# A change to a kernel

A Trainium2 kernel in raw Bass. Each change is traced through the code before it is run; then its result is given, and at the end why.

## The inputs

From the reference program:

~~~python
kernel_name = 'mk_rec_standalone_d1_rec_r8_3c8f42'
~~~

The reference program's inputs, by name, type and shape:

~~~text
r_dense: float32 [2048, 13]
r_sparse_idx: int32 [2048, 26]
L0_rec_emb: float32 [26, 12500, 64]
L0_rec_Wb0: float32 [13, 512]
L0_rec_bb0: float32 [512]
L0_rec_Wb1: float32 [512, 256]
L0_rec_bb1: float32 [256]
L0_rec_Wb2: float32 [256, 64]
L0_rec_bb2: float32 [64]
L0_rec_Wt0: float32 [415, 512]
L0_rec_bt0: float32 [512]
L0_rec_Wt1: float32 [512, 256]
L0_rec_bt1: float32 [256]
L0_rec_Wt2: float32 [256, 1]
L0_rec_bt2: float32 [1]
~~~

## The kernel

This version passes the check below. Parts that the changes do not touch are left out, as marked.

~~~python
from contextlib import ExitStack
import concourse.bass as bass
from concourse import mybir
import numpy as np
ALU = mybir.AluOpType
ACT = mybir.ActivationFunctionType
F32 = mybir.dt.float32
I32 = mybir.dt.int32
U8 = mybir.dt.uint8
P = 128
BATCH = 2048
TABLES = 26
VOCAB = 12500
DIM = 64
DENSE = 13
B0, B1 = 512, 256
T0, T1 = 512, 256
STEP = 2 * P
STEPS = BATCH // STEP
CHUNK = 4 * P
CHUNKS = BATCH // CHUNK
FIRST_CHUNKS = CHUNKS // 2
VECS = TABLES + 1
DSLOT = TABLES
SLOTS = 32
DELTAS = (VECS - 1) // 2
WRAP = VECS + DELTAS
PAIR_TILES = 3
PAIR_ROWS = DELTAS * VECS // PAIR_TILES
D_ROWS = DIM + 1
BOTTOM_LOADS = 7
RUNS = [(t, min(4, TABLES - t)) for t in range(0, TABLES, 4)]
NR = len(RUNS)
FETCHED = TABLES - 1
GATHERED = [min(n, FETCHED - t) for t, n in RUNS]
HEAD = 4
HEAD_COLS = 2 * RUNS[HEAD][0]
STEP_COLS = 2 * FETCHED
ROW_BYTES = 4 * DIM
PARTS = 4
PART = P // PARTS
HALF = 16
def top_row_order():
    order = np.full((PAIR_TILES + 1, P), DIM + DELTAS * VECS + 1, np.int64)
    for delta in range(1, DELTAS + 1):
        for i in range(VECS):
            j = (i + delta) % VECS
            hi, lo = max(i, j), min(i, j)
            tile, row = divmod((delta - 1) * VECS + i, PAIR_ROWS)
            order[tile, row] = DIM + hi * (hi - 1) // 2 + lo
    order[PAIR_TILES, 0:DIM] = np.arange(DIM)
    order[PAIR_TILES, DIM] = DIM + DELTAS * VECS
    return order
def build(nc, x, idx, fetch_idx, emb, wb0, bb0, wb1, bb1, wb2, bb2, wt0, wt1, bt1, wt2, bt2, out):
    emb_rows = emb.rearrange("t v d -> (t v) d")
    emb_bytes = emb.rearrange("t v d -> (t v d)").bitcast(U8)
    with ExitStack() as ctx:
        def sb(name, shape, dt=F32):
            return ctx.enter_context(nc.sbuf_tensor(name, shape, dt))
        def ps(name, shape):
            return ctx.enter_context(nc.psum_tensor(name, shape, F32))
        def sem(name):
            return ctx.enter_context(nc.semaphore(name))
        wb0_sb = sb("wb0_sb", [DENSE, B0])
        wb1_sb = sb("wb1_sb", [P, B0 // P, B1])
        wb2_sb = sb("wb2_sb", [P, B1 // P, DIM])
        wt0_sb = sb("wt0_sb", [P, PAIR_TILES + 1, T0])
        wt1_sb = sb("wt1_sb", [P, T0 // P, T1])
        bb0_sb = sb("bb0_sb", [P, B0 // P])
        bb1_sb = sb("bb1_sb", [P, B1 // P])
        bb2_sb = sb("bb2_sb", [DIM, 1])
        bt1_sb = sb("bt1_sb", [1, T1])
        wt2_sb = sb("wt2_sb", [P, T1])
        bt2_sb = sb("bt2_sb", [P, 1])
        ident = sb("ident", [P, P])
        ones = sb("ones", [P, P])
        idx_raw = sb("idx_raw", [P, STEPS * STEP_COLS], I32)
        idx_neg = sb("idx_neg", [P, STEPS * STEP_COLS], I32)
        idx_base = sb("idx_base", [P, STEPS * STEP_COLS], I32)
        idx_row = sb("idx_row", [P, STEPS * STEP_COLS], I32)
        idx_step = sb("idx_step", [P, STEP_COLS], I32)
        fetch_raw = sb("fetch_raw", [2 * PARTS, STEPS * PART], I32)
        fetch_neg = sb("fetch_neg", [2 * PARTS, STEPS * PART], I32)
# ... lines 84 to 89 left out
        d_t = sb("d_t", [D_ROWS, 2, P])
        rows = sb("rows", [P, TABLES, 2 * DIM])
        vecs_st = sb("vecs_st", [P, P, SLOTS])
        vecs_mv = sb("vecs_mv", [P, P, 2, VECS])
        gram_s = [sb(f"gram_s{u}", [P, WRAP * SLOTS]) for u in range(2)]
        feat = sb("feat", [P, 2, DELTAS * VECS])
        feat_t = sb("feat_t", [PAIR_ROWS, 2, PAIR_TILES, P])
        ht0_t = sb("ht0_t", [P, T0 // P, P])
        ht1_w = sb("ht1_w", [P, T1])
        logits = sb("logits", [P, 2 * STEPS])
        probs = sb("probs", [P, 2 * STEPS])
        ps_turn = [ps(f"ps_turn{b}", [P, 4, P]) for b in range(2)]
        ps_gram = ps("ps_gram", [P, 2, 512])
        ps_feat = [ps(f"ps_feat{u}", [P, 4, P]) for u in range(2)]
# ... lines 104 to 108 left out
        top_loaded = sem("top_loaded")
# ... lines 110 to 114 left out
        idx_done = sem("idx_done")
        head_staged = sem("head_staged")
        rest_staged = sem("rest_staged")
        gathers_begun = sem("gathers_begun")
        rows_landed = [sem(f"rows_landed{r}") for r in range(NR)]
        rows_landed_last = [[sem(f"rows_landed_last{h}_{r}") for r in range(NR)] for h in range(2)]
        rows_turned = sem("rows_turned")
        fetch_idx_loaded = sem("fetch_idx_loaded")
        fetch_done = sem("fetch_done")
        fetch_landed = [[[sem(f"fetch_landed{h}_{side}_{q}") for q in range(PARTS // 2)] for side in range(2)]
# ... lines 125 to 134 left out
        vecs_act = sem("vecs_act")
        vecs_dve = sem("vecs_dve")
        gram_summed = sem("gram_summed")
        gram_turned = sem("gram_turned")
        feat_packed = sem("feat_packed")
        feat_turned = sem("feat_turned")
        feat_moved = sem("feat_moved")
        t0_summed = sem("t0_summed")
# ... lines 143 to 151 left out
        def top_0_blocks(u, side):
            if side == 0:
                return ps_t0[:, 0:2 * P].rearrange("p (m c) -> p m c", m=2)
            return ps_feat[u][:, 0:2, :]
# ... lines 156 to 161 left out
                yield vecs_mv[part, :, h, first:first + n].rearrange("p c t -> p t c"), bank[part, 0:n, :]
        def unit_products(n):
            return ps_gram[:, :, 0:HALF * VECS].rearrange("p b (c v) -> p v b c", v=VECS)[:, 0:n]
        def turned_half(h, r):
            first, n = RUNS[r]
            part = slice(DIM * h, DIM * (h + 1))
            return (vecs_st[part, :, first:first + n].rearrange("p c t -> p t c"),
                    ps_turn[(h * NR + r) % 2][part, 0:n, :])
        def load_places(engine, h, q, i):
            _, places = nc.values_load_multi_w_load_instructions(
                fetch_at[h * PARTS + q:h * PARTS + q + 1, bass.ds(i * PART, PART)], engines=(engine,),
# ... lines 173 to 182 left out
        def _(sp):
            sp.dma_start(idx_raw[:, 0:STEP_COLS], idx[:, 0:STEP_COLS]).then_inc(idx_loaded, 16)
            sp.dma_start(fetch_raw[:, :], fetch_idx).then_inc(fetch_idx_loaded, 16)
            sp.dma_start(idx_raw[:, STEP_COLS:], idx[:, STEP_COLS:]).then_inc(idx_rest_loaded, 16)
            sp.dma_start(wb0_sb[:, :], wb0).then_inc(bottom_loaded, 16)
            sp.dma_start(wb1_sb[:, :, :], wb1.rearrange("(k p) n -> p k n", p=P)).then_inc(bottom_loaded, 16)
            sp.dma_start(wb2_sb[:, :, :], wb2.rearrange("(k p) n -> p k n", p=P)).then_inc(bottom_loaded, 16)
            sp.dma_start(wt0_sb[:, :, :], wt0.rearrange("k p n -> p k n")).then_inc(top_loaded, 16)
            sp.dma_start(wt1_sb[:, :, :], wt1.rearrange("(k p) n -> p k n", p=P)).then_inc(top_loaded, 16)
            sp.wait_ge(fetch_done, 4)
            with sp.Fori(0, STEPS // 2) as k:
                for side in range(2):
                    sp.wait_ge(fetched_moved, k * 2 + (side + 1))
                    for q in range(PARTS):
                        places = load_places(mybir.EngineType.SP, 0, q, k * 2 + side)
                        for j in range(PART):
                            sp.dma_start(landing(side, 0, q * PART + j), emb_bytes[bass.ds(places[j], ROW_BYTES)])\
                                .then_inc(fetch_landed[0][side][q // 2], 16)
            sp.wait_ge(probs_ready, 1)
            sp.dma_start(out.rearrange("(p n) -> p n", p=P), probs[:, :]).then_inc(out_stored, 16)
            sp.wait_ge(out_stored, 16)
        @block.gpsimd
        def _(pool):
            nc.gpsimd.iota(idx_base[:, :], [[0, STEPS], [VOCAB, FETCHED], [0, 2]], base=0,
                           channel_multiplier=0).then_inc(base_ready, 1)
            pool.wait_ge(filled, 1)
            nc.gpsimd.affine_select(out=ident[:, :], in_=ones[:, :], pattern=[[-1, P]], compare_op=ALU.is_equal,
# ... lines 210 to 213 left out
            def begin(i, staged, hi):
                pool.wait_ge(staged, i + 1)
                pool.wait_ge(rows_turned, i * NR + hi)
                pool.sem_inc(gathers_begun, 1)
            def gather(t, h, landed):
                c = 2 * t + h
                nc.gpsimd.indirect_dma_start(
                    rows[:, t, h * DIM:(h + 1) * DIM], None, emb_rows,
                    bass.IndirectOffsetOnAxis(idx_step[:, c:c + 1], 0)).then_inc(landed, 16)
# ... lines 223 to 227 left out
                        for t in range(first, first + GATHERED[r]):
                            for h in range(2):
                                gather(t, h, rows_landed[r])
            for h in range(2):
                for staged, lo, hi in parts:
                    if h == 0:
                        begin(STEPS - 1, staged, hi)
                    for r in range(lo, hi):
                        first = RUNS[r][0]
                        for t in range(first, first + GATHERED[r]):
                            gather(t, h, rows_landed_last[h][r])
        @block.tensor
        def _(pe):
            def bottom_0(c):
                for m in range(B0 // P):
                    nc.tensor.matmul(ps_b0[m], wb0_sb[:, m * P:(m + 1) * P], x_t[:, bass.ds(c * CHUNK, CHUNK)],
                                     start=True, stop=True).then_inc(b0_summed, 1)
            def bottom_12(c, last=False):
                pe.wait_ge(b0_relu, c + 1)
                for m in range(B1 // P):
                    for k in range(B0 // P):
                        summed = nc.tensor.matmul((ps_t0, ps_t1)[m][:, :], wb1_sb[:, k, m * P:(m + 1) * P],
                                                  hb0[:, k, :], start=(k == 0), stop=(k == B0 // P - 1))
                    summed.then_inc(b1_summed, 1)
                if not last:
                    bottom_0(c + 1)
                pe.wait_ge(b1_relu, c + 1)
                for k in range(B1 // P):
                    summed = nc.tensor.matmul(ps_b2, wb2_sb[:, k, :], hb1[:, k, :],
                                              start=(k == 0), stop=(k == B1 // P - 1))
                summed.then_inc(b2_summed, 1)
# ... lines 259 to 265 left out
                for j in range(n):
                    turned = nc.tensor.transpose(ps_turn[r % 2][:, j, :], rows[:, first + j, :], ident[:, :])
                turned.then_inc(rows_turned, 1)
            def turn_last(h, r):
                first, n = RUNS[r]
                k = h * NR + r
                pe.wait_ge(rows_landed_last[h][r], 16 * GATHERED[r])
                if r == NR - 1:
                    pe.wait_ge(fetched_moved, STEPS + 2)
                if k >= 2 and k % 2 == 0:
                    pe.wait_ge(vecs_act, k // 2)
                if k >= 2 and k % 2 == 1:
                    pe.wait_ge(vecs_dve, (STEPS - 1) * NR + k // 2)
                cols = DIM * (h + 1)
                for j in range(n):
                    turned = nc.tensor.transpose(ps_turn[k % 2][0:cols, j, :], rows[:, first + j, 0:cols], ident[:, :])
                turned.then_inc(rows_turned, 1)
            def gram(i, u):
                if u == 0:
                    pe.wait_ge(vecs_dve, (i + 1) * NR)
# ... lines 286 to 296 left out
                summed.then_inc(gram_summed, 1)
            def gram_last(h):
                i = STEPS - 1
                pe.wait_ge(vecs_act, (NR * (h + 1) + 1) // 2)
                pe.wait_ge(vecs_dve, i * NR + NR * (h + 1) // 2)
                if h == 0:
                    pe.wait_ge(d_placed, STEPS)
                else:
                    pe.wait_ge(gram_turned, i * 4 + 2)
                part = slice(DIM * h, DIM * (h + 1))
                for u in range(2):
                    for g in range(HALF):
                        for v in range(4):
                            c = 64 * u + 16 * v + g
                            summed = nc.tensor.matmul(
                                ps_gram[32 * v:32 * v + 32, u, g * VECS:(g + 1) * VECS],
                                vecs_st[part, c, :], vecs_st[part, c, 0:VECS],
                                start=True, stop=True, tile_position=(DIM * h, 32 * v))
                summed.then_inc(gram_summed, 1)
            def turn_feat(i, u):
                pe.wait_ge(feat_packed, i * 2 + u + 1)
                for k in range(PAIR_TILES):
                    turned = nc.tensor.transpose(ps_feat[u][0:PAIR_ROWS, k, :],
                                                 feat[:, u, k * PAIR_ROWS:(k + 1) * PAIR_ROWS], ident[:, :])
                turned.then_inc(feat_turned, 1)
            def top_0_d(i, u, m):
                if m == 0 and u == 0:
                    pe.wait_ge(d_copied, i + 1)
                if m == 0 and u == 1:
                    pe.wait_ge(t0_low, i * 2 + 1)
                nc.tensor.matmul(top_0_blocks(u, m // 2)[:, m % 2, :], wt0_sb[0:D_ROWS, PAIR_TILES, m * P:(m + 1) * P],
                                 d_t[:, u, :], start=True, stop=False)
            def top_0_pairs(i, u, m):
                for k in range(PAIR_TILES):
                    summed = nc.tensor.matmul(top_0_blocks(u, m // 2)[:, m % 2, :],
                                              wt0_sb[0:PAIR_ROWS, k, m * P:(m + 1) * P],
                                              feat_t[:, u, k, :], start=False, stop=(k == PAIR_TILES - 1))
                if m % 2 == 1:
                    summed.then_inc(t0_summed, 1)
            def top_0(i, u, blocks=range(T0 // P), begun=False):
                for m in blocks:
                    if m > 0 or not begun:
                        top_0_d(i, u, m)
                    if m == 0:
                        pe.wait_ge(feat_moved, i * 2 + u + 1)
                    top_0_pairs(i, u, m)
            def top_1_bias(i, u):
                if u == 1:
                    pe.wait_ge(logit_ready, i * 2 + 1)
                nc.tensor.matmul(ps_t1[:, 0:T1], ones[0:1, :], bt1_sb[:, :], start=True, stop=False)
            def top_1_sum(i, u):
                for k in range(T0 // P):
                    if k == 0:
                        pe.wait_ge(t0_low, i * 2 + u + 1)
                    if k == 2:
                        pe.wait_ge(t0_high, i * 2 + u + 1)
                    summed = nc.tensor.matmul(ps_t1[:, 0:T1], ht0_t[:, k, :], wt1_sb[:, k, :],
                                              start=False, stop=(k == T0 // P - 1))
                summed.then_inc(t1_summed, 1)
# ... lines 356 to 358 left out
            def first_step():
                for c in range(FIRST_CHUNKS, CHUNKS):
                    pe.wait_ge(d_ready, c)
                    turn(0, 2 * (c - FIRST_CHUNKS))
                    turn(0, 2 * (c - FIRST_CHUNKS) + 1)
                    bottom_12(c, last=(c == CHUNKS - 1))
                pe.wait_ge(d_ready, CHUNKS)
                for r in range(2 * (CHUNKS - FIRST_CHUNKS), NR):
                    turn(0, r)
                gram(0, 0)
                gram(0, 1)
                turn_feat(0, 0)
                turn_feat(0, 1)
            def land(i, turn_run):
                turn_run(0)
                top_0(i - 1, 0)
                turn_run(1)
                turn_run(2)
                top_1(i - 1, 0)
                top_0(i - 1, 1)
                turn_run(3)
                turn_run(4)
                top_1(i - 1, 1)
                turn_run(5)
                turn_run(6)
# ... lines 384 to 388 left out
                turn_feat(i, 1)
            def last_step():
                i = STEPS - 1
                land(i, lambda r: turn_last(0, r))
                gram_last(0)
                turn_last(1, 0)
                turn_feat(i, 0)
                for r in range(1, NR - 3):
                    turn_last(1, r)
                top_0(i, 0, blocks=range(0, 2))
                turn_last(1, NR - 3)
                top_0(i, 0, blocks=range(2, 4))
                top_1_bias(i, 0)
                turn_last(1, NR - 2)
                top_1_sum(i, 0)
                turn_last(1, NR - 1)
                gram_last(1)
                top_0_d(i, 1, 0)
                top_1_bias(i, 1)
                turn_feat(i, 1)
                top_0(i, 1, begun=True)
                top_1_sum(i, 1)
            pe.wait_ge(bottom_loaded, 16 * BOTTOM_LOADS)
            bottom_0(0)
            with pe.Fori(0, FIRST_CHUNKS) as c:
                bottom_12(c)
            pe.wait_ge(ident_ready, 1)
            first_step()
            pe.wait_ge(top_loaded, 16 * 5)
            with pe.Fori(1, STEPS - 1) as i:
                step(i)
            last_step()
        @block.scalar
        def _(act):
            def place_d_last():
                for h in range(2):
                    placed = nc.scalar.activation(vecs_st[DIM * h:DIM * (h + 1), :, DSLOT],
                                                  d_all[:, bass.ds((STEPS - 1) * STEP + h * P, P)], ACT.Copy)
                placed.then_inc(d_placed, 1)
            def spread_last(h, r):
                act.wait_ge(rows_turned, (STEPS + h) * NR + r + 1)
                nc.scalar.activation(*turned_half(h, r), ACT.Copy).then_inc(vecs_act, 1)
            def copy_d_last():
                d = d_all[:, bass.ds((STEPS - 1) * STEP, STEP)]
                for h in range(2):
                    copied = nc.scalar.activation(
                        d_t[0:DIM, h, :].rearrange("d (v u g) -> d v u g", v=4, u=2),
                        d[:, h * P:(h + 1) * P].rearrange("d (u v g) -> d v u g", u=2, v=4), ACT.Copy)
                copied.then_inc(d_copied, 1)
            def pack(i, u):
                act.wait_ge(gram_turned, i * 4 + 2 * u + 2)
                nc.scalar.activation(*unrolled_pairs(u), ACT.Copy).then_inc(feat_packed, 1)
            def move_feat(i, u):
                act.wait_ge(feat_turned, i * 2 + u + 1)
                nc.scalar.activation(feat_t[:, u, :, :], ps_feat[u][0:PAIR_ROWS, 0:PAIR_TILES, :],
                                     ACT.Copy).then_inc(feat_moved, 1)
            def relu_top(i, u):
                act.wait_ge(t0_summed, i * 4 + 2 * u + 1)
                nc.scalar.activation(ht0_t[:, 0:2, :], top_0_blocks(u, 0), ACT.Relu).then_inc(t0_low, 1)
            def last_step():
                i = STEPS - 1
                spread_last(0, 0)
                place_d_last()
                relu_top(i - 1, 0)
                spread_last(0, 2)
                relu_top(i - 1, 1)
                spread_last(0, 4)
                copy_d_last()
                spread_last(0, 6)
                pack(i, 0)
                move_feat(i, 0)
                spread_last(1, 1)
                spread_last(1, 3)
                relu_top(i, 0)
                spread_last(1, 5)
                pack(i, 1)
                move_feat(i, 1)
                relu_top(i, 1)
            act.dma_start(x_t[:, :], x).then_inc(bottom_loaded, 16)
            act.dma_start(bb0_sb[:, :], bb0).then_inc(bottom_loaded, 16)
            act.dma_start(bb1_sb[:, :], bb1).then_inc(bottom_loaded, 16)
# ... lines 470 to 484 left out
            act.wait_ge(d_ready, CHUNKS)
            act.wait_ge(pads_ready, 3)
            last_step()
            act.wait_ge(top_loaded, 16 * 5)
            act.wait_ge(logit_ready, 2 * STEPS)
            act.wait_ge(table_ready, 1)
            nc.scalar.activation(probs[:, :], logits[:, :], ACT.Sigmoid, bias=bt2_sb[:, 0:1]).then_inc(probs_ready, 1)
        @block.vector
        def _(dve):
# ... lines 494 to 498 left out
            def bottom_0(c):
                for m in range(B0 // P):
                    dve.wait_ge(b0_summed, c * 4 + m + 1)
                    moved = nc.vector.tensor_scalar(hb0[:, m, :], ps_b0[m], bb0_sb[:, m:m + 1], 0.0, ALU.add, ALU.max)
                moved.then_inc(b0_relu, 1)
            def bottom_12(c, last=False):
                for m in range(B1 // P):
                    dve.wait_ge(b1_summed, c * 2 + m + 1)
                    moved = nc.vector.tensor_scalar(hb1[:, m, :], (ps_t0, ps_t1)[m][:, :], bb1_sb[:, m:m + 1], 0.0,
                                                    ALU.add, ALU.max)
                moved.then_inc(b1_relu, 1)
                if not last:
                    bottom_0(c + 1)
                dve.wait_ge(b2_summed, c + 1)
                nc.vector.tensor_scalar(d_all[:, bass.ds(c * CHUNK, CHUNK)], ps_b2, bb2_sb[:, 0:1], 0.0,
                                        ALU.add, ALU.max).then_inc(d_ready, 1)
# ... lines 515 to 533 left out
                for to, source in turned_rows(r):
                    moved = nc.vector.tensor_copy(to, source)
                moved.then_inc(vecs_dve, 1)
            def spread_last(h, r):
                dve.wait_ge(rows_turned, (STEPS + h) * NR + r + 1)
                nc.vector.tensor_copy(*turned_half(h, r)).then_inc(vecs_dve, 1)
            def turn_gram(i, u):
                dve.wait_ge(gram_summed, i * 2 + u + 1)
                nc.vector.transpose(gram_s[u][:, 0:VECS * SLOTS], unit_products(VECS)).then_inc(gram_turned, 1)
                nc.vector.transpose(gram_s[u][:, VECS * SLOTS:WRAP * SLOTS], unit_products(DELTAS))\
                    .then_inc(gram_turned, 1)
            def pack(i, u):
                dve.wait_ge(gram_turned, i * 4 + 2 * u + 2)
                nc.vector.tensor_copy(*unrolled_pairs(u)).then_inc(feat_packed, 1)
            def move_feat(i, u):
                dve.wait_ge(feat_turned, i * 2 + u + 1)
                nc.vector.tensor_copy(feat_t[:, u, :, :], ps_feat[u][0:PAIR_ROWS, 0:PAIR_TILES, :])\
                    .then_inc(feat_moved, 1)
# ... lines 552 to 554 left out
            def relu_high(i, u):
                dve.wait_ge(t0_summed, i * 4 + 2 * u + 2)
                nc.vector.tensor_scalar(ht0_t[:, 2:4, :], top_0_blocks(u, 1), 0.0, None, ALU.max).then_inc(t0_high, 1)
            def logit(i, u):
                dve.wait_ge(t1_summed, i * 2 + u + 1)
                nc.vector.scalar_tensor_tensor(out=ht1_w[:, :], in0=ps_t1[:, 0:T1], scalar=0.0, in1=wt2_sb[:, :],
                                               op0=ALU.max, op1=ALU.mult,
                                               accum_out=logits[:, bass.ds(i * 2 + u, 1)]).then_inc(logit_ready, 1)
# ... lines 563 to 573 left out
            def first_step():
                dve.wait_ge(d_ready, FIRST_CHUNKS)
                spread(0, 0)
                spread(0, 1)
                place_d(0)
                copy_d(0)
                stage_head(0)
                for c in range(FIRST_CHUNKS, CHUNKS):
                    bottom_12(c, last=(c == CHUNKS - 1))
                    spread(0, 2 * (c - FIRST_CHUNKS) + 2)
                    spread(0, 2 * (c - FIRST_CHUNKS) + 3)
                move_fetched(0, 0, 1)
                stage_rest(0)
                spread(0, NR - 1)
                products(0)
# ... lines 589 to 607 left out
                products(i)
            def last_step():
                i = STEPS - 1
                spread_last(0, 1)
                relu_high(i - 1, 0)
                logit(i - 1, 0)
                spread_last(0, 3)
                relu_high(i - 1, 1)
                logit(i - 1, 1)
                move_fetched(i, i % 2, STEPS // 2)
                spread_last(0, 5)
                turn_gram(i, 0)
                spread_last(1, 0)
                spread_last(1, 2)
                spread_last(1, 4)
                relu_high(i, 0)
                spread_last(1, 6)
                logit(i, 0)
                turn_gram(i, 1)
                relu_high(i, 1)
                logit(i, 1)
            nc.vector.memset(ones[:, :], 1.0).then_inc(filled, 1)
            for n, (lo, hi) in enumerate(((0, STEP_COLS), (STEP_COLS, STEPS * STEP_COLS))):
                raw, neg = idx_raw[:, lo:hi], idx_neg[:, lo:hi]
                dve.wait_ge((idx_loaded, idx_rest_loaded)[n], 16)
                nc.vector.tensor_scalar(neg, raw, 0, VOCAB, ALU.is_lt, ALU.mult).then_inc(idx_done, 1)
                dve.wait_ge(idx_done, n * 3 + 1)
                nc.vector.scalar_tensor_tensor(out=raw, in0=raw, scalar=VOCAB - 1, in1=neg,
                                               op0=ALU.min, op1=ALU.add).then_inc(idx_done, 1)
                dve.wait_ge(idx_done, n * 3 + 2)
                if n == 0:
                    dve.wait_ge(base_ready, 1)
                    for to, staged, a, b in ((idx_step, head_staged, 0, HEAD_COLS), (idx_step, rest_staged, HEAD_COLS, hi)):
                        nc.vector.scalar_tensor_tensor(out=to[:, a:b], in0=raw[:, a:b], scalar=0, in1=idx_base[:, a:b],
# ... lines 642 to 659 left out
            bottom_0(0)
            with dve.Fori(0, FIRST_CHUNKS) as c:
                bottom_12(c)
            dve.wait_ge(top_loaded, 16 * 5)
            dve.wait_ge(pads_ready, 3)
            first_step()
            dve.wait_ge(d_ready, CHUNKS)
# ... lines 667 to 670 left out
def kernel(**inputs):
    import concourse.bacc as bacc
    from concourse.bass_utils import run_bass_kernel_spmd as run
    def get(name):
        return np.ascontiguousarray(inputs[name])
    wt0_rows = np.concatenate([get("L0_rec_Wt0"), get("L0_rec_bt0").reshape(1, T0),
                               np.zeros((1, T0), np.float32)])
    def by_step(a, axes, last_axes):
        most = a.reshape(4, 16, 2, STEPS, 2, -1).transpose(axes)
        last = a.reshape(4, 2, 16, STEPS, 2, -1).transpose(last_axes)
        at = axes.index(3)
        return np.concatenate([most.take(range(STEPS - 1), at), last.take([STEPS - 1], at)], at)
    idx = by_step(get("r_sparse_idx"), (4, 0, 1, 3, 5, 2), (1, 0, 2, 3, 5, 4)).reshape(P, STEPS, TABLES, 2)
    arrays = {
        "x": by_step(get("r_dense"), (5, 3, 2, 4, 0, 1), (5, 3, 4, 1, 0, 2)).reshape(DENSE, BATCH),
        "idx": np.ascontiguousarray(idx[:, :, 0:FETCHED, :]).reshape(P, STEPS * STEP_COLS),
        "fetch_idx": np.ascontiguousarray(idx[:, :, FETCHED, :].reshape(PARTS, PART, STEPS, 2).transpose(3, 0, 2, 1))
                       .reshape(2 * PARTS, STEPS * PART),
        "emb": get("L0_rec_emb"),
# ... lines 690 to 693 left out
        "wb2": get("L0_rec_Wb2"),
        "bb2": get("L0_rec_bb2").reshape(DIM, 1),
        "wt0": wt0_rows[top_row_order()],
        "wt1": get("L0_rec_Wt1"),
        "bt1": get("L0_rec_bt1").reshape(1, T1),
        "wt2": get("L0_rec_Wt2").reshape(T1),
        "bt2": get("L0_rec_bt2").reshape(1),
    }
    nc = bacc.Bacc("TRN2", target_bir_lowering=False, num_devices=1)
    args = [nc.dram_tensor("in_" + name, a.shape, mybir.dt.from_np(a.dtype), kind="ExternalInput").ap()
            for name, a in arrays.items()]
    out = nc.dram_tensor("out_0", (BATCH,), F32, kind="ExternalOutput").ap()
# ... lines 706 to 709 left out
~~~

## The check

Each version is built for the chip and then run in the instruction-level simulator with its race detector on. The run must end, and the outputs must be finite and agree with the reference within bounds. A version can fail by a data race, a semaphore race, a deadlock, NaN or inf, wrong values, a read of memory that it has not written, or a refusal by the build. The simulator fills memory that was never written with NaN and refuses most reads of bytes that still belong to an earlier tile.

## Change 1, to the kernel above

~~~diff
--- before.py
+++ after.py
@@ -40,6 +40,14 @@
 PARTS = 4
 PART = P // PARTS
 HALF = 16
+LATE = 4 * HEAD
+LATE_N = 8
+LATE_TILES = LATE_N // 4
+QUARTERS = 4
+LATE_RUNS = [(q, 0, LATE_TILES) for q in range(QUARTERS - 1)] + [(QUARTERS - 1, k, 1) for k in range(LATE_TILES)]
+LAST_RUNS = [(0, r) for r in range(NR)] + [(1, NR - 1)] + [(1, r) for r in range(HEAD)]
+LAST_NR = len(LAST_RUNS)
+IDX_COLS = STEPS * STEP_COLS + QUARTERS * LATE_TILES
 def top_row_order():
     order = np.full((PAIR_TILES + 1, P), DIM + DELTAS * VECS + 1, np.int64)
     for delta in range(1, DELTAS + 1):
@@ -51,7 +59,17 @@
     order[PAIR_TILES, 0:DIM] = np.arange(DIM)
     order[PAIR_TILES, DIM] = DIM + DELTAS * VECS
     return order
-def build(nc, x, idx, fetch_idx, emb, wb0, bb0, wb1, bb1, wb2, bb2, wt0, wt1, bt1, wt2, bt2, out):
+def late_row_order():
+    order = np.full((LATE_TILES, P), DIM + DELTAS * VECS + 1, np.int64)
+    for k in range(LATE_TILES):
+        for jj in range(4):
+            j = LATE + 4 * k + jj
+            for i in range(VECS):
+                if i < j or i >= LATE + LATE_N:
+                    hi, lo = max(i, j), min(i, j)
+                    order[k, 32 * jj + i] = DIM + hi * (hi - 1) // 2 + lo
+    return order
+def build(nc, x, idx, fetch_idx, emb, wb0, bb0, wb1, bb1, wb2, bb2, wt0, wt0_late, wt1, bt1, wt2, bt2, out):
     emb_rows = emb.rearrange("t v d -> (t v) d")
     emb_bytes = emb.rearrange("t v d -> (t v d)").bitcast(U8)
     with ExitStack() as ctx:
@@ -65,6 +83,7 @@
         wb1_sb = sb("wb1_sb", [P, B0 // P, B1])
         wb2_sb = sb("wb2_sb", [P, B1 // P, DIM])
         wt0_sb = sb("wt0_sb", [P, PAIR_TILES + 1, T0])
+        wt0_late_sb = sb("wt0_late_sb", [P, LATE_TILES, T0])
         wt1_sb = sb("wt1_sb", [P, T0 // P, T1])
         bb0_sb = sb("bb0_sb", [P, B0 // P])
         bb1_sb = sb("bb1_sb", [P, B1 // P])
@@ -74,10 +93,10 @@
         bt2_sb = sb("bt2_sb", [P, 1])
         ident = sb("ident", [P, P])
         ones = sb("ones", [P, P])
-        idx_raw = sb("idx_raw", [P, STEPS * STEP_COLS], I32)
-        idx_neg = sb("idx_neg", [P, STEPS * STEP_COLS], I32)
-        idx_base = sb("idx_base", [P, STEPS * STEP_COLS], I32)
-        idx_row = sb("idx_row", [P, STEPS * STEP_COLS], I32)
+        idx_raw = sb("idx_raw", [P, IDX_COLS], I32)
+        idx_neg = sb("idx_neg", [P, IDX_COLS], I32)
+        idx_base = sb("idx_base", [P, IDX_COLS], I32)
+        idx_row = sb("idx_row", [P, IDX_COLS], I32)
         idx_step = sb("idx_step", [P, STEP_COLS], I32)
         fetch_raw = sb("fetch_raw", [2 * PARTS, STEPS * PART], I32)
         fetch_neg = sb("fetch_neg", [2 * PARTS, STEPS * PART], I32)
@@ -94,6 +113,8 @@
         gram_s = [sb(f"gram_s{u}", [P, WRAP * SLOTS]) for u in range(2)]
         feat = sb("feat", [P, 2, DELTAS * VECS])
         feat_t = sb("feat_t", [PAIR_ROWS, 2, PAIR_TILES, P])
+        late_s = sb("late_s", [P, LATE_TILES, P])
+        late_t = sb("late_t", [P, LATE_TILES, P])
         ht0_t = sb("ht0_t", [P, T0 // P, P])
         ht1_w = sb("ht1_w", [P, T1])
         logits = sb("logits", [P, 2 * STEPS])
@@ -118,6 +139,14 @@
         gathers_begun = sem("gathers_begun")
         rows_landed = [sem(f"rows_landed{r}") for r in range(NR)]
         rows_landed_last = [[sem(f"rows_landed_last{h}_{r}") for r in range(NR)] for h in range(2)]
+        late_landed = [sem(f"late_landed{n}") for n in range(len(LATE_RUNS))]
+        late_base_ready = sem("late_base_ready")
+        late_cleared = sem("late_cleared")
+        late_summed = sem("late_summed")
+        late_stood = sem("late_stood")
+        late_turned = sem("late_turned")
+        late_low = sem("late_low")
+        late_high = sem("late_high")
         rows_turned = sem("rows_turned")
         fetch_idx_loaded = sem("fetch_idx_loaded")
         fetch_done = sem("fetch_done")
@@ -162,11 +191,21 @@
                 yield vecs_mv[part, :, h, first:first + n].rearrange("p c t -> p t c"), bank[part, 0:n, :]
         def unit_products(n):
             return ps_gram[:, :, 0:HALF * VECS].rearrange("p b (c v) -> p v b c", v=VECS)[:, 0:n]
-        def turned_half(h, r):
+        def turned_half(k):
+            h, r = LAST_RUNS[k]
             first, n = RUNS[r]
             part = slice(DIM * h, DIM * (h + 1))
-            return (vecs_st[part, :, first:first + n].rearrange("p c t -> p t c"),
-                    ps_turn[(h * NR + r) % 2][part, 0:n, :])
+            return vecs_st[part, :, first:first + n].rearrange("p c t -> p t c"), ps_turn[k % 2][part, 0:n, :]
+        def late_rows(q, k):
+            return rows[:, LATE + LATE_TILES * q + k, :]
+        def turned_late(l):
+            q, tile, n = LATE_RUNS[l]
+            u, g = q // 2, 8 * (q % 2)
+            to = vecs_st[DIM:2 * DIM, :, LATE + 4 * tile:LATE + 4 * (tile + n)]
+            to = to.rearrange("p (u v g) (n t) -> p n u g t v", u=2, v=4, t=4)
+            return [(to[:, j, u, g:g + 8].rearrange("p g t v -> p t v g"),
+                     ps_turn[(LAST_NR + l) % 2][DIM:2 * DIM, j, :].rearrange("p (t v g) -> p t v g", t=4, v=4))
+                    for j in range(n)]
         def load_places(engine, h, q, i):
             _, places = nc.values_load_multi_w_load_instructions(
                 fetch_at[h * PARTS + q:h * PARTS + q + 1, bass.ds(i * PART, PART)], engines=(engine,),
@@ -188,6 +227,7 @@
             sp.dma_start(wb1_sb[:, :, :], wb1.rearrange("(k p) n -> p k n", p=P)).then_inc(bottom_loaded, 16)
             sp.dma_start(wb2_sb[:, :, :], wb2.rearrange("(k p) n -> p k n", p=P)).then_inc(bottom_loaded, 16)
             sp.dma_start(wt0_sb[:, :, :], wt0.rearrange("k p n -> p k n")).then_inc(top_loaded, 16)
+            sp.dma_start(wt0_late_sb[:, :, :], wt0_late.rearrange("k p n -> p k n")).then_inc(top_loaded, 16)
             sp.dma_start(wt1_sb[:, :, :], wt1.rearrange("(k p) n -> p k n", p=P)).then_inc(top_loaded, 16)
             sp.wait_ge(fetch_done, 4)
             with sp.Fori(0, STEPS // 2) as k:
@@ -203,7 +243,7 @@
             sp.wait_ge(out_stored, 16)
         @block.gpsimd
         def _(pool):
-            nc.gpsimd.iota(idx_base[:, :], [[0, STEPS], [VOCAB, FETCHED], [0, 2]], base=0,
+            nc.gpsimd.iota(idx_base[:, 0:STEPS * STEP_COLS], [[0, STEPS], [VOCAB, FETCHED], [0, 2]], base=0,
                            channel_multiplier=0).then_inc(base_ready, 1)
             pool.wait_ge(filled, 1)
             nc.gpsimd.affine_select(out=ident[:, :], in_=ones[:, :], pattern=[[-1, P]], compare_op=ALU.is_equal,
@@ -228,14 +268,22 @@
                         for t in range(first, first + GATHERED[r]):
                             for h in range(2):
                                 gather(t, h, rows_landed[r])
-            for h in range(2):
-                for staged, lo, hi in parts:
-                    if h == 0:
-                        begin(STEPS - 1, staged, hi)
-                    for r in range(lo, hi):
-                        first = RUNS[r][0]
-                        for t in range(first, first + GATHERED[r]):
-                            gather(t, h, rows_landed_last[h][r])
+            for staged, lo, hi in parts:
+                begin(STEPS - 1, staged, hi)
+                for r in range(lo, hi):
+                    first = RUNS[r][0]
+                    for t in range(first, first + GATHERED[r]):
+                        gather(t, 0, rows_landed_last[0][r])
+            for h, r in LAST_RUNS[NR:]:
+                first = RUNS[r][0]
+                for t in range(first, first + GATHERED[r]):
+                    gather(t, h, rows_landed_last[h][r])
+            pool.wait_ge(idx_done, 6)
+            for l, (q, tile, n) in enumerate(LATE_RUNS):
+                for k in range(tile, tile + n):
+                    c = STEPS * STEP_COLS + k * QUARTERS + q
+                    nc.gpsimd.indirect_dma_start(late_rows(q, k)[:, DIM:], None, emb_rows,
+                                                 bass.IndirectOffsetOnAxis(idx_row[:, c:c + 1], 0)).then_inc(late_landed[l], 16)
         @block.tensor
         def _(pe):
             def bottom_0(c):
@@ -266,9 +314,9 @@
                 for j in range(n):
                     turned = nc.tensor.transpose(ps_turn[r % 2][:, j, :], rows[:, first + j, :], ident[:, :])
                 turned.then_inc(rows_turned, 1)
-            def turn_last(h, r):
+            def turn_last(k):
+                h, r = LAST_RUNS[k]
                 first, n = RUNS[r]
-                k = h * NR + r
                 pe.wait_ge(rows_landed_last[h][r], 16 * GATHERED[r])
                 if r == NR - 1:
                     pe.wait_ge(fetched_moved, STEPS + 2)
@@ -279,6 +327,17 @@
                 cols = DIM * (h + 1)
                 for j in range(n):
                     turned = nc.tensor.transpose(ps_turn[k % 2][0:cols, j, :], rows[:, first + j, 0:cols], ident[:, :])
+                turned.then_inc(rows_turned, 1)
+            def turn_late(l):
+                q, tile, n = LATE_RUNS[l]
+                k = LAST_NR + l
+                pe.wait_ge(late_landed[l], 16 * n)
+                if k % 2 == 0:
+                    pe.wait_ge(vecs_act, k // 2)
+                else:
+                    pe.wait_ge(vecs_dve, (STEPS - 1) * NR + k // 2)
+                for j in range(n):
+                    turned = nc.tensor.transpose(ps_turn[k % 2][:, j, :], late_rows(q, tile + j), ident[:, :])
                 turned.then_inc(rows_turned, 1)
             def gram(i, u):
                 if u == 0:
@@ -297,11 +356,13 @@
                 summed.then_inc(gram_summed, 1)
             def gram_last(h):
                 i = STEPS - 1
-                pe.wait_ge(vecs_act, (NR * (h + 1) + 1) // 2)
-                pe.wait_ge(vecs_dve, i * NR + NR * (h + 1) // 2)
+                done = (NR, LAST_NR)[h]
+                pe.wait_ge(vecs_act, (done + 1) // 2)
+                pe.wait_ge(vecs_dve, i * NR + done // 2)
                 if h == 0:
                     pe.wait_ge(d_placed, STEPS)
                 else:
+                    pe.wait_ge(late_cleared, 1)
                     pe.wait_ge(gram_turned, i * 4 + 2)
                 part = slice(DIM * h, DIM * (h + 1))
                 for u in range(2):
@@ -313,30 +374,61 @@
                                 vecs_st[part, c, :], vecs_st[part, c, 0:VECS],
                                 start=True, stop=True, tile_position=(DIM * h, 32 * v))
                 summed.then_inc(gram_summed, 1)
+            def gram_late(q):
+                if q == 0:
+                    pe.wait_ge(gram_turned, STEPS * 4)
+                done = LAST_NR + (q + 1 if q < QUARTERS - 1 else len(LATE_RUNS))
+                pe.wait_ge(vecs_act, (done + 1) // 2)
+                pe.wait_ge(vecs_dve, (STEPS - 1) * NR + done // 2)
+                part = slice(DIM, 2 * DIM)
+                u = q // 2
+                for g in range(8 * (q % 2), 8 * (q % 2) + 8):
+                    for v in range(4):
+                        c = 64 * u + 16 * v + g
+                        summed = nc.tensor.matmul(
+                            ps_gram[32 * v:32 * v + 32, u, g * LATE_N:(g + 1) * LATE_N],
+                            vecs_st[part, c, :], vecs_st[part, c, LATE:LATE + LATE_N],
+                            start=True, stop=True, tile_position=(DIM, 32 * v))
+                summed.then_inc(late_summed, 1)
+            def turn_late_feat():
+                pe.wait_ge(late_stood, 1)
+                for k in range(LATE_TILES):
+                    turned = nc.tensor.transpose(ps_feat[0][:, k, :], late_s[:, k, :], ident[:, :])
+                turned.then_inc(late_turned, 1)
+            def top_0_late(m):
+                if m == 0:
+                    pe.wait_ge(late_low, 1)
+                for k in range(LATE_TILES):
+                    if m == 0 and k == 1:
+                        pe.wait_ge(late_high, 1)
+                    summed = nc.tensor.matmul(top_0_blocks(1, m // 2)[:, m % 2, :],
+                                              wt0_late_sb[:, k, m * P:(m + 1) * P],
+                                              late_t[:, k, :], start=False, stop=(k == LATE_TILES - 1))
+                if m % 2 == 1:
+                    summed.then_inc(t0_summed, 1)
             def turn_feat(i, u):
                 pe.wait_ge(feat_packed, i * 2 + u + 1)
                 for k in range(PAIR_TILES):
                     turned = nc.tensor.transpose(ps_feat[u][0:PAIR_ROWS, k, :],
                                                  feat[:, u, k * PAIR_ROWS:(k + 1) * PAIR_ROWS], ident[:, :])
                 turned.then_inc(feat_turned, 1)
-            def top_0_d(i, u, m):
+            def top_0_d(i, u, m, shared=False):
                 if m == 0 and u == 0:
                     pe.wait_ge(d_copied, i + 1)
                 if m == 0 and u == 1:
                     pe.wait_ge(t0_low, i * 2 + 1)
                 nc.tensor.matmul(top_0_blocks(u, m // 2)[:, m % 2, :], wt0_sb[0:D_ROWS, PAIR_TILES, m * P:(m + 1) * P],
-                                 d_t[:, u, :], start=True, stop=False)
-            def top_0_pairs(i, u, m):
+                                 d_t[:, u, :], start=(not shared or m % 2 == 0), stop=False)
+            def top_0_pairs(i, u, m, closed=True):
                 for k in range(PAIR_TILES):
                     summed = nc.tensor.matmul(top_0_blocks(u, m // 2)[:, m % 2, :],
                                               wt0_sb[0:PAIR_ROWS, k, m * P:(m + 1) * P],
-                                              feat_t[:, u, k, :], start=False, stop=(k == PAIR_TILES - 1))
-                if m % 2 == 1:
+                                              feat_t[:, u, k, :], start=False, stop=(closed and k == PAIR_TILES - 1))
+                if closed and m % 2 == 1:
                     summed.then_inc(t0_summed, 1)
-            def top_0(i, u, blocks=range(T0 // P), begun=False):
+            def top_0(i, u, blocks=range(T0 // P)):
                 for m in blocks:
-                    if m > 0 or not begun:
-                        top_0_d(i, u, m)
+                    top_0_d(i, u, m)
                     if m == 0:
                         pe.wait_ge(feat_moved, i * 2 + u + 1)
                     top_0_pairs(i, u, m)
@@ -389,24 +481,42 @@
                 turn_feat(i, 1)
             def last_step():
                 i = STEPS - 1
-                land(i, lambda r: turn_last(0, r))
+                land(i, turn_last)
                 gram_last(0)
-                turn_last(1, 0)
+                turn_last(7)
+                turn_last(8)
                 turn_feat(i, 0)
-                for r in range(1, NR - 3):
-                    turn_last(1, r)
                 top_0(i, 0, blocks=range(0, 2))
-                turn_last(1, NR - 3)
+                turn_last(9)
                 top_0(i, 0, blocks=range(2, 4))
                 top_1_bias(i, 0)
-                turn_last(1, NR - 2)
+                turn_last(10)
                 top_1_sum(i, 0)
-                turn_last(1, NR - 1)
+                top_0_d(i, 1, 0, shared=True)
+                top_0_d(i, 1, 1, shared=True)
+                turn_last(11)
                 gram_last(1)
-                top_0_d(i, 1, 0)
+                turn_late(0)
+                turn_late(1)
+                turn_feat(i, 1)
+                gram_late(0)
+                gram_late(1)
+                turn_late(2)
+                pe.wait_ge(feat_moved, STEPS * 2)
+                top_0_pairs(i, 1, 0, closed=False)
+                top_0_pairs(i, 1, 1, closed=False)
+                turn_late(3)
+                gram_late(2)
+                turn_late(4)
+                top_0_d(i, 1, 2, shared=True)
+                top_0_pairs(i, 1, 2, closed=False)
+                gram_late(3)
+                top_0_d(i, 1, 3, shared=True)
+                top_0_pairs(i, 1, 3, closed=False)
                 top_1_bias(i, 1)
-                turn_feat(i, 1)
-                top_0(i, 1, begun=True)
+                turn_late_feat()
+                for m in range(T0 // P):
+                    top_0_late(m)
                 top_1_sum(i, 1)
             pe.wait_ge(bottom_loaded, 16 * BOTTOM_LOADS)
             bottom_0(0)
@@ -414,7 +524,7 @@
                 bottom_12(c)
             pe.wait_ge(ident_ready, 1)
             first_step()
-            pe.wait_ge(top_loaded, 16 * 5)
+            pe.wait_ge(top_loaded, 16 * 6)
             with pe.Fori(1, STEPS - 1) as i:
                 step(i)
             last_step()
@@ -425,9 +535,17 @@
                     placed = nc.scalar.activation(vecs_st[DIM * h:DIM * (h + 1), :, DSLOT],
                                                   d_all[:, bass.ds((STEPS - 1) * STEP + h * P, P)], ACT.Copy)
                 placed.then_inc(d_placed, 1)
-            def spread_last(h, r):
-                act.wait_ge(rows_turned, (STEPS + h) * NR + r + 1)
-                nc.scalar.activation(*turned_half(h, r), ACT.Copy).then_inc(vecs_act, 1)
+            def spread_last(k):
+                act.wait_ge(rows_turned, STEPS * NR + k + 1)
+                nc.scalar.activation(*turned_half(k), ACT.Copy).then_inc(vecs_act, 1)
+            def spread_late(l):
+                act.wait_ge(rows_turned, STEPS * NR + LAST_NR + l + 1)
+                for to, source in turned_late(l):
+                    moved = nc.scalar.activation(to, source, ACT.Copy)
+                moved.then_inc(vecs_act, 1)
+            def move_late():
+                act.wait_ge(late_turned, 1)
+                nc.scalar.activation(late_t[:, 0, :], ps_feat[0][:, 0, :], ACT.Copy).then_inc(late_low, 1)
             def copy_d_last():
                 d = d_all[:, bass.ds((STEPS - 1) * STEP, STEP)]
                 for h in range(2):
@@ -447,22 +565,25 @@
                 nc.scalar.activation(ht0_t[:, 0:2, :], top_0_blocks(u, 0), ACT.Relu).then_inc(t0_low, 1)
             def last_step():
                 i = STEPS - 1
-                spread_last(0, 0)
+                spread_last(0)
                 place_d_last()
                 relu_top(i - 1, 0)
-                spread_last(0, 2)
+                spread_last(2)
                 relu_top(i - 1, 1)
-                spread_last(0, 4)
+                spread_last(4)
                 copy_d_last()
-                spread_last(0, 6)
+                spread_last(6)
                 pack(i, 0)
                 move_feat(i, 0)
-                spread_last(1, 1)
-                spread_last(1, 3)
+                spread_last(8)
                 relu_top(i, 0)
-                spread_last(1, 5)
+                spread_last(10)
+                spread_late(0)
                 pack(i, 1)
                 move_feat(i, 1)
+                spread_late(2)
+                spread_late(4)
+                move_late()
                 relu_top(i, 1)
             act.dma_start(x_t[:, :], x).then_inc(bottom_loaded, 16)
             act.dma_start(bb0_sb[:, :], bb0).then_inc(bottom_loaded, 16)
@@ -485,7 +606,7 @@
             act.wait_ge(d_ready, CHUNKS)
             act.wait_ge(pads_ready, 3)
             last_step()
-            act.wait_ge(top_loaded, 16 * 5)
+            act.wait_ge(top_loaded, 16 * 6)
             act.wait_ge(logit_ready, 2 * STEPS)
             act.wait_ge(table_ready, 1)
             nc.scalar.activation(probs[:, :], logits[:, :], ACT.Sigmoid, bias=bt2_sb[:, 0:1]).then_inc(probs_ready, 1)
@@ -534,9 +655,24 @@
                 for to, source in turned_rows(r):
                     moved = nc.vector.tensor_copy(to, source)
                 moved.then_inc(vecs_dve, 1)
-            def spread_last(h, r):
-                dve.wait_ge(rows_turned, (STEPS + h) * NR + r + 1)
-                nc.vector.tensor_copy(*turned_half(h, r)).then_inc(vecs_dve, 1)
+            def spread_last(k):
+                dve.wait_ge(rows_turned, STEPS * NR + k + 1)
+                nc.vector.tensor_copy(*turned_half(k)).then_inc(vecs_dve, 1)
+            def clear_late():
+                dve.wait_ge(gram_summed, (STEPS - 1) * 2)
+                nc.vector.memset(vecs_st[DIM:2 * DIM, :, LATE:LATE + LATE_N], 0.0).then_inc(late_cleared, 1)
+            def spread_late(l):
+                dve.wait_ge(rows_turned, STEPS * NR + LAST_NR + l + 1)
+                for to, source in turned_late(l):
+                    moved = nc.vector.tensor_copy(to, source)
+                moved.then_inc(vecs_dve, 1)
+            def stand_late():
+                dve.wait_ge(late_summed, QUARTERS)
+                products = ps_gram[:, :, 0:HALF * LATE_N].rearrange("p b (c v) -> p v b c", v=LATE_N)
+                nc.vector.transpose(late_s[:, :, :].rearrange("p k c -> p (k c)"), products).then_inc(late_stood, 1)
+            def move_late():
+                dve.wait_ge(late_turned, 1)
+                nc.vector.tensor_copy(late_t[:, 1, :], ps_feat[0][:, 1, :]).then_inc(late_high, 1)
             def turn_gram(i, u):
                 dve.wait_ge(gram_summed, i * 2 + u + 1)
                 nc.vector.transpose(gram_s[u][:, 0:VECS * SLOTS], unit_products(VECS)).then_inc(gram_turned, 1)
@@ -608,26 +744,35 @@
                 products(i)
             def last_step():
                 i = STEPS - 1
-                spread_last(0, 1)
+                spread_last(1)
                 relu_high(i - 1, 0)
                 logit(i - 1, 0)
-                spread_last(0, 3)
+                clear_late()
+                spread_last(3)
                 relu_high(i - 1, 1)
                 logit(i - 1, 1)
                 move_fetched(i, i % 2, STEPS // 2)
-                spread_last(0, 5)
+                spread_last(5)
                 turn_gram(i, 0)
-                spread_last(1, 0)
-                spread_last(1, 2)
-                spread_last(1, 4)
+                spread_last(7)
+                spread_last(9)
                 relu_high(i, 0)
-                spread_last(1, 6)
                 logit(i, 0)
+                spread_last(11)
                 turn_gram(i, 1)
+                spread_late(1)
+                spread_late(3)
+                stand_late()
+                move_late()
                 relu_high(i, 1)
                 logit(i, 1)
             nc.vector.memset(ones[:, :], 1.0).then_inc(filled, 1)
-            for n, (lo, hi) in enumerate(((0, STEP_COLS), (STEP_COLS, STEPS * STEP_COLS))):
+            for jj in range(4):
+                for k in range(LATE_TILES):
+                    c = STEPS * STEP_COLS + k * QUARTERS
+                    nc.vector.memset(idx_base[32 * jj:32 * (jj + 1), c:c + QUARTERS], (LATE + 4 * k + jj) * VOCAB)\
+                        .then_inc(late_base_ready, 1)
+            for n, (lo, hi) in enumerate(((0, STEP_COLS), (STEP_COLS, IDX_COLS))):
                 raw, neg = idx_raw[:, lo:hi], idx_neg[:, lo:hi]
                 dve.wait_ge((idx_loaded, idx_rest_loaded)[n], 16)
                 nc.vector.tensor_scalar(neg, raw, 0, VOCAB, ALU.is_lt, ALU.mult).then_inc(idx_done, 1)
@@ -635,6 +780,8 @@
                 nc.vector.scalar_tensor_tensor(out=raw, in0=raw, scalar=VOCAB - 1, in1=neg,
                                                op0=ALU.min, op1=ALU.add).then_inc(idx_done, 1)
                 dve.wait_ge(idx_done, n * 3 + 2)
+                if n == 1:
+                    dve.wait_ge(late_base_ready, 4 * LATE_TILES)
                 if n == 0:
                     dve.wait_ge(base_ready, 1)
                     for to, staged, a, b in ((idx_step, head_staged, 0, HEAD_COLS), (idx_step, rest_staged, HEAD_COLS, hi)):
@@ -660,7 +807,7 @@
             bottom_0(0)
             with dve.Fori(0, FIRST_CHUNKS) as c:
                 bottom_12(c)
-            dve.wait_ge(top_loaded, 16 * 5)
+            dve.wait_ge(top_loaded, 16 * 6)
             dve.wait_ge(pads_ready, 3)
             first_step()
             dve.wait_ge(d_ready, CHUNKS)
@@ -681,9 +828,11 @@
         at = axes.index(3)
         return np.concatenate([most.take(range(STEPS - 1), at), last.take([STEPS - 1], at)], at)
     idx = by_step(get("r_sparse_idx"), (4, 0, 1, 3, 5, 2), (1, 0, 2, 3, 5, 4)).reshape(P, STEPS, TABLES, 2)
+    late_idx = idx[:, STEPS - 1, LATE:LATE + LATE_N, 1].reshape(2, 4, 2, 8, LATE_TILES, 4)
+    late_idx = late_idx.transpose(5, 1, 3, 4, 0, 2).reshape(P, QUARTERS * LATE_TILES)
     arrays = {
         "x": by_step(get("r_dense"), (5, 3, 2, 4, 0, 1), (5, 3, 4, 1, 0, 2)).reshape(DENSE, BATCH),
-        "idx": np.ascontiguousarray(idx[:, :, 0:FETCHED, :]).reshape(P, STEPS * STEP_COLS),
+        "idx": np.concatenate([np.ascontiguousarray(idx[:, :, 0:FETCHED, :]).reshape(P, STEPS * STEP_COLS), late_idx], 1),
         "fetch_idx": np.ascontiguousarray(idx[:, :, FETCHED, :].reshape(PARTS, PART, STEPS, 2).transpose(3, 0, 2, 1))
                        .reshape(2 * PARTS, STEPS * PART),
         "emb": get("L0_rec_emb"),
@@ -694,6 +843,7 @@
         "wb2": get("L0_rec_Wb2"),
         "bb2": get("L0_rec_bb2").reshape(DIM, 1),
         "wt0": wt0_rows[top_row_order()],
+        "wt0_late": wt0_rows[late_row_order()],
         "wt1": get("L0_rec_Wt1"),
         "bt1": get("L0_rec_bt1").reshape(1, T1),
         "wt2": get("L0_rec_Wt2").reshape(T1),
~~~

### Trace

1. The diff, hunk by hunk.
- Constants: `LATE` = 16, `LATE_N` = 8, `LATE_TILES` = 2, five `LATE_RUNS`, `LAST_NR` = 12, `IDX_COLS` = 408.
- `late_row_order`, the `wt0_late` argument and `wt0_late_sb`.
- Index tiles grow by 8 columns; `late_s`, `late_t` and the `late_*` semaphores are new.
- `turned_half(k)` uses bank `k % 2`; `late_rows` and `turned_late` are new.
- SP: a sixth load on `top_loaded`.
- Pool: the iota covers 400 columns; h=1 gathers run 6, 0, 1, 2, 3; eight late gathers follow.
- PE: `turn_last(k)`, `turn_late`, `gram_late` (`ps_gram`), `turn_late_feat` (`ps_feat[0]`), `top_0_late`, the `shared` and `closed` flags, a new `last_step`.
- ACT: `spread_late`, `move_late` (reads `ps_feat[0][:, 0, :]`).
- DVE: `clear_late`, `spread_late`, `stand_late`, `move_late` (reads `ps_feat[0][:, 1, :]`), `idx_base` memsets.
- Waits on `top_loaded` become 96; the host builds `late_idx` and `wt0_late`.

2. Turn counters. Before the change `spread_last` waited `(STEPS + h) * NR + r + 1`, which is 56 + k + 1, so the offset of 56 is kept. PE issues turns k = 0..16 in order. ACT takes the even k (0..10, then late 0, 2, 4 as k = 12, 14, 16). DVE takes the odd k (1..11, then late 1, 3 as k = 13, 15).
Does a turn overwrite a bank not yet read? `turn_late(0)`, k=12, waits `vecs_act` ≥ 6, which spread 10 supplies. `turn_late(1)`, k=13, waits `vecs_dve` ≥ 49+6, from spread 11. `turn_late(4)`, k=16, waits `vecs_act` ≥ 8, from k=14. Each wait names the previous reader of that bank.

3. Gram counts. `gram_last(1)` has done=12: ACT ≥ 6, DVE ≥ 55. `gram_late(0)` has done=13: ACT ≥ 7, which covers k=12. For q=1, done=14 and DVE ≥ 56 covers k=13. For q=3, done=17: ACT ≥ 9, DVE ≥ 57. All values are reached.
`gram_late(0)` overwrites `ps_gram` after `gram_turned` ≥ 32, the second transpose of `turn_gram(7, 1)`. `stand_late` waits `late_summed` ≥ 4.

4. `clear_late` against `spread_late`. The memset waits `gram_summed` ≥ 14, the end of step 6's grams. `gram_last(1)` waits `late_cleared`, and `turn_late(0)` follows it on PE, so the later writes to slots 16..23 come after the clear.
`spread_late(0)` writes those slots while `gram_last(1)` may read them. It waits `rows_turned` from a transpose issued after those matmuls. The Trainium skill page "TensorE: Matmul & The Clock Gate" states that matmuls start and end in program order, and that a transpose is a matmul. That orders the pair. `gram` is partly left out.

5. Late gathers into `rows[:, 16..23, 64:]`. Is the earlier reader finished? `begin(7, staged, hi)` waits `rows_turned` ≥ 49 + hi, which on the 56 offset covers step 6's turns of runs 4 and 5, if `parts` ends at NR; `parts` is left out. `turn_last` for h=0 reads only columns 0:64. Eight tiles are `LATE + 2q + k` = 16..23, each written once. `turn_late` waits 16·n on its own semaphore. `idx_done` ≥ 6 needs a third increment for n=1, in lines left out. Nothing printed fails here.

6. Accumulation flags for u=1. Blocks 0 and 1 share `ps_t0`. `top_0_d(7,1,0)` has start=True; block 1 has start=False on other columns, whose bits were just cleared, so it overwrites. The Trainium skill page "PSUM — Partial Sum Buffer" gives this idiom as working for disjoint columns.
Blocks 2 and 3 sit in `ps_feat[1]`. `turn_feat(7,1)` writes there first, and `top_0_d(7,1,2)` starts after `feat_moved` ≥ 16. No other start lands in either bank before `top_0_late`: `top_1_bias` goes to `ps_t1`, `turn_late_feat` to `ps_feat[0]`. The sums stay intact on the chip's rule; whether the builder accepts it is not printed.
`top_0_d(7,1,0)` waits `t0_low` ≥ 15, from `relu_top(7,0)`, which ACT runs before `spread_last(10)`.

7. Late weights. A pair with one late member j and an early i is row 32·jj + i for i < 16 or i ≥ 24. Two late members appear once, where i < j. The diagonal and the padding slots map to the zero row. In the main gram the late slots are zero for h=1, so nothing is counted twice. `late_s` is laid out as (v, b, c) with partition 32v' + i, and the DVE transpose works on 32×32 blocks, as in `turn_gram`: block v yields sample partitions and columns 32v + i, which matches `order[k, 32 * jj + i]`.

8. Deadlock? PE `turn_feat(7,1)` needs `pack(7,1)` on ACT, which needs `gram_turned` ≥ 32 from DVE `turn_gram(7,1)`, which needs `gram_last(1)`, already issued. ACT's `spread_late(0)` ahead of it needs `turn_late(0)`, also issued. `spread_late(1)` follows `turn_gram` on DVE, and PE needs it only at `gram_late(1)`. `top_1_bias(7,1)` needs `logit(7,0)`, done earlier on DVE. No cycle forms.

9. `ps_feat[0]` before `turn_late_feat`. The previous reader is `relu_high(7,0)` on DVE, through `top_0_blocks(0, 1)`. `top_1_sum(7,0)` waits `t0_high` ≥ 15 earlier on PE, so the write comes after that read.

10. `ps_feat[0]` after `turn_late_feat`. Its shape is `[P, 4, P]` fp32: 512 × 4 B = 2 KiB per partition, exactly one bank. Tile k=0 occupies bytes 0..511 and k=1 bytes 512..1023 of it, on all 128 partitions.
ACT: `act.wait_ge(late_turned, 1)`, then `nc.scalar.activation(late_t[:, 0, :], ps_feat[0][:, 0, :], ACT.Copy)`.
DVE: `dve.wait_ge(late_turned, 1)`, then `nc.vector.tensor_copy(late_t[:, 1, :], ps_feat[0][:, 1, :])`.
Does anything order the two reads? Both are released by the same single increment. ACT's preceding instruction is `spread_late(4)` and DVE's is `stand_late`; both finish before `late_turned` rises. Neither engine waits on `late_low` or `late_high`; only PE does, in `top_0_late`. The two reads therefore start together, in one bank and in all four quadrants.
The Trainium skill page "PSUM — Partial Sum Buffer" states that two different engines on one bank and quadrant collide, a ScalarE read with a VectorE read included, even on disjoint columns, and that the readers mostly get wrong data. The code before the change splits its ACT and DVE readers over different tensors (`top_0_blocks` side 0 in `ps_t0`, side 1 in `ps_feat`; alternate `ps_turn` banks). This new pair has no such split.

11. Remaining places. The `idx_base` memsets write at most 23 × 12500 = 287500, below 2^24, and `late_base_ready` ≥ 8 precedes the read. `top_loaded` waits at 96 match five loads plus one. `late_t` is read by PE after `late_low` and `late_high`. SBUF grows by about 6 KiB per partition.

12. Weighing. Counters, start flags and layouts close, and no deadlock appears. A fault that follows from printed lines is step 10: the unordered ACT and DVE reads of the single bank `ps_feat[0]`, present on every schedule. The doubt is whether the detector reports a read against a read; a refusal of the shared accumulation group is a lesser possibility. The forecast is a PSUM bank conflict at the two `move_late` copies.

Verdict before the run: it fails with a data race (chance of passing: 42 in 100).

### Result

The version failed with a data race.

~~~text
PsumBankConflict: PSUM bank conflict (core 0): Activation READ(ps_feat0) and the earlier DVE READ(ps_feat0) both use PSUM bank 4, partitions 0-31, and nothing orders them: the earlier instruction is DVE instruction #370 and engine Activation is only synchronized with DVE instructions through #369.
Prior Instruction I-3835 : DVE TensorCopy wait:S[late_turned]>=1 out=[dt.float32@late_t_set+128:[[256, 128], [1, 128]]] in=[dt.float32@ps_feat0_set+128:[[512, 128], [1, 128]]]  update:S[late_high]++1
Current Instruction I-3277 : ACT Activation wait:S[late_turned]>=1 out=[dt.float32@late_t_set:[[256, 128], [1, 128]]] in=[dt.float32@ps_feat0_set:[[512, 128], [1, 128]], 0, 1, 0] func=ActivationFunctionType.Copy  update:S[late_low]++1
~~~

## Why change 1 failed

Another version passed the same check. Against the failing version:

~~~diff
--- before.py
+++ after.py
@@ -196,6 +196,7 @@
             first, n = RUNS[r]
             part = slice(DIM * h, DIM * (h + 1))
             return vecs_st[part, :, first:first + n].rearrange("p c t -> p t c"), ps_turn[k % 2][part, 0:n, :]
+        late_blocks = [ps_feat[0][:, 0, :], ps_turn[1][:, 0, :]]
         def late_rows(q, k):
             return rows[:, LATE + LATE_TILES * q + k, :]
         def turned_late(l):
@@ -393,7 +394,7 @@
             def turn_late_feat():
                 pe.wait_ge(late_stood, 1)
                 for k in range(LATE_TILES):
-                    turned = nc.tensor.transpose(ps_feat[0][:, k, :], late_s[:, k, :], ident[:, :])
+                    turned = nc.tensor.transpose(late_blocks[k], late_s[:, k, :], ident[:, :])
                 turned.then_inc(late_turned, 1)
             def top_0_late(m):
                 if m == 0:
@@ -403,7 +404,7 @@
                         pe.wait_ge(late_high, 1)
                     summed = nc.tensor.matmul(top_0_blocks(1, m // 2)[:, m % 2, :],
                                               wt0_late_sb[:, k, m * P:(m + 1) * P],
-                                              late_t[:, k, :], start=False, stop=(k == LATE_TILES - 1))
+                                              late_t[:, k, :], start=False, stop=(m % 2 == 1 and k == LATE_TILES - 1))
                 if m % 2 == 1:
                     summed.then_inc(t0_summed, 1)
             def turn_feat(i, u):
@@ -545,7 +546,7 @@
                 moved.then_inc(vecs_act, 1)
             def move_late():
                 act.wait_ge(late_turned, 1)
-                nc.scalar.activation(late_t[:, 0, :], ps_feat[0][:, 0, :], ACT.Copy).then_inc(late_low, 1)
+                nc.scalar.activation(late_t[:, 0, :], late_blocks[0], ACT.Copy).then_inc(late_low, 1)
             def copy_d_last():
                 d = d_all[:, bass.ds((STEPS - 1) * STEP, STEP)]
                 for h in range(2):
@@ -672,7 +673,7 @@
                 nc.vector.transpose(late_s[:, :, :].rearrange("p k c -> p (k c)"), products).then_inc(late_stood, 1)
             def move_late():
                 dve.wait_ge(late_turned, 1)
-                nc.vector.tensor_copy(late_t[:, 1, :], ps_feat[0][:, 1, :]).then_inc(late_high, 1)
+                nc.vector.tensor_copy(late_t[:, 1, :], late_blocks[1]).then_inc(late_high, 1)
             def turn_gram(i, u):
                 dve.wait_ge(gram_summed, i * 2 + u + 1)
                 nc.vector.transpose(gram_s[u][:, 0:VECS * SLOTS], unit_products(VECS)).then_inc(gram_turned, 1)
~~~

`turn_late_feat` writes both late tiles into `ps_feat[0]`. Its shape `[P, 4, P]` in fp32 is 512 × 4 B = 2 KiB per partition, one bank, which the message calls bank 4. One increment of `late_turned` releases both `move_late` copies. I-3835 on DVE reads `ps_feat[0][:, 1, :]` and I-3277 on ACT reads `ps_feat[0][:, 0, :]`. ACT never waits on `late_high`. It is ordered only behind `stand_late`, through `late_stood` and `late_turned`, likely the message's DVE #369.

The rule stands in the message and in the Trainium skill page "PSUM — Partial Sum Buffer", and the two agree: two engines must not use one bank and quadrant at once, even for two reads of disjoint columns. By that page a chip raises `PSUM_COLLISION` and the readers mostly get wrong data (not run on a chip).

The repair defines `late_blocks = [ps_feat[0][:, 0, :], ps_turn[1][:, 0, :]]` and uses it for the transposes and both copies. DVE then reads another bank, which cures the fault. The diff also changes the `stop` flag in `top_0_late`, so that only the odd block closes the group that its bank's two blocks share; that line has no part in the reported conflict. The last earlier reader of `ps_turn[1]` is `spread_late(3)` on DVE, and `gram_late(3)` waits for it with `vecs_dve` ≥ 57 before `turn_late_feat` writes.

The trace in hindsight. The forecast was right, and for the cause reported: step 10 decided it, naming both copies, the single bank and the shared wait. Step 7 gives `late_s` the (v, b, c) layout that belongs to its source view `products`. The result settles the doubt of step 12: the detector reports a read against a read. It also settles the build doubt of step 6, since the version built and ran up to these copies. The `top_0_late` matmuls after them were not run in this version, and the passing version changes their `stop` flag, so whether the simulator takes the flags as first written is not shown; step 6 weighed only the start flags. Steps 4 and 5 rested on left-out lines (`gram`, `parts`, the sixth `idx_done` increment). The trace named no second fault.

To carry over. When a change splits a PSUM evacuation between ScalarE and VectorE, compute the bank of each source. Slices of one 2 KiB tensor on the same partitions, when each of the two engines reads one, need an order between the two reads, such as a wait, or a move to separate banks.
